# A change to a kernel

A Trainium2 kernel in raw Bass. Each change is traced through the code before it is run; then its result is given, and at the end why.

## The inputs

From the reference program:

~~~python
kernel_name = 'mk_lm_tower_d2_tok_ids1024_r4_f1807c'
~~~

The reference program's inputs, by name, type and shape:

~~~text
x: int32 [2, 1024]
L0_tok_emb: float32 [8000, 256]
L0_tok_Wq: float32 [256, 256]
L0_tok_bq: float32 [256]
L0_tok_Wk: float32 [256, 256]
L0_tok_bk: float32 [256]
L0_tok_Wv: float32 [256, 256]
L0_tok_bv: float32 [256]
L0_tok_Wo: float32 [256, 256]
L0_tok_bo: float32 [256]
L0_attn_Wq: float32 [256, 256]
L0_attn_bq: float32 [256]
L0_attn_Wk: float32 [256, 256]
L0_attn_bk: float32 [256]
L0_attn_Wv: float32 [256, 256]
L0_attn_bv: float32 [256]
L0_attn_Wo: float32 [256, 256]
L0_attn_bo: float32 [256]
L0_attn_Wqs: float32 [3, 16]
L0_attn_bqs: float32 [3]
L0_attn_Wks: float32 [3, 16]
L0_attn_bks: float32 [3]
L0_attn_Wvs: float32 [3, 16]
L0_attn_bvs: float32 [3]
L0_attn_temp: float32 []
L0_ffn_clip_x: float32 [1]
L0_ffn_clip_down: float32 [1]
L0_ffn_w_gate: float32 [704, 256]
L0_ffn_w_up: float32 [704, 256]
L0_ffn_w_down: float32 [256, 704]
L1_attn_norm_weight: float32 [256]
L1_attn_router_w: float32 [8, 256]
L1_attn_router_b: float32 [8]
L1_attn_w_hg: float32 [8, 512, 256]
L1_attn_w_out: float32 [8, 256, 256]
L1_ffn_Wqkv: float32 [6, 256, 3072]
L1_ffn_q_scale: float32 [6, 64]
L1_ffn_k_scale: float32 [6, 64]
L1_ffn_Wo: float32 [6, 1024, 256]
L1_ffn_ln_g: float32 [6, 256]
L1_ffn_ln_b: float32 [6, 256]
L1_ffn_W1: float32 [6, 256, 1364]
L1_ffn_b1: float32 [6, 1364]
L1_ffn_W2: float32 [6, 682, 256]
L1_ffn_b2: float32 [6, 256]
~~~

## The kernel

This version passes the check below. Parts that the changes do not touch are left out, as marked.

~~~python
from contextlib import ExitStack
import numpy as np
import concourse.bass as bass
from concourse import mybir
P = 128
D = 256
BATCH = 2
SEQ = 1024
TOK = BATCH * SEQ
TILES = TOK // P
QT = SEQ // P
DC = D // P
CH = 512
CHUNKS = TOK // CH
HEADS = 16
HD = D // HEADS
VOCAB = 8000
ITERS = BATCH * HEADS
VW = 32
# ... lines 20 to 27 left out
class Core:
    def __init__(self, nc, ctx, ins, out):
        self.nc, self.ctx, self.ins, self.out = nc, ctx, ins, out
        self.n = 0
    def sem(self, name):
        self.n += 1
        return self.nc.alloc_semaphore(name=f"{name}_{self.n}")
    def sb(self, ctx, name, shape, dt=F32):
        self.n += 1
        return ctx.enter_context(self.nc.sbuf_tensor(f"{name}_{self.n}", shape, dt))
def wait(eng, sem, value):
    if isinstance(value, int) and value <= 0:
# ... lines 40 to 46 stand in the diff
    qs, ks = at
    for blk in range(4):
# ... lines 49 to 55 stand in the diff
        idf = c.sb(ctx, "idf", [P, 2, TILES])
        row = c.sb(ctx, "row", [P, TILES], I32)
        XT = c.sb(ctx, "XT", [P, 2, DC, CH])
        wq = c.sb(ctx, "wq", [P, 2, DC, D])
        wv = c.sb(ctx, "wv", [P, DC, D])
        bqk = c.sb(ctx, "bqk", [P, 2, DC])
# ... lines 62 to 78 stand in the diff
                with nc.allow_non_contiguous_dma(reason="token ids, 8 KB once, and bias columns"):
                    sp.dma_start(ids[:, :], ins["x"].rearrange("b (t p) -> p (b t)", p=P)).then_inc(ids_loaded, 16)
                    sp.dma_start(c.ident[:, :], ins["identity"]).then_inc(ident_loaded, 16)
                    for i, name in enumerate(("q", "k")):
                        sp.dma_start(wq[:, i, :, :], ins[f"L0_tok_W{name}_T"].rearrange("(k p) n -> p k n", p=P)).then_inc(qk_loaded, 16)
                        sp.dma_start(bqk[:, i, :], ins[f"L0_tok_b{name}"].rearrange("(k p) -> p k", p=P)).then_inc(qk_loaded, 16)
                    sp.dma_start(wv[:, :, :], ins["L0_tok_Wv_T"].rearrange("(k p) n -> p k n", p=P)).then_inc(v_loaded, 16)
# ... lines 86 to 108 stand in the diff
                for t in range(TILES):
                    pool.indirect_dma_start(
                        out=c.X[:, t, :], out_offset=None, in_=ins["L0_tok_emb"],
                        in_offset=bass.IndirectOffsetOnAxis(ap=row[:, t:t + 1], axis=0)).then_inc(gathered[t // PAIR], 16)
            @block.tensor
            def _(pe):
                def turn(g):
# ... lines 116 to 119 left out
                    for i in range(PAIR):
                        for k in range(DC):
                            mm = pe.transpose(c.PS[:, g % 2, (PAIR * k + i) * P:(PAIR * k + i + 1) * P],
                                              c.X[:, PAIR * g + i, k * P:(k + 1) * P], c.ident[:, :])
                    mm.then_inc(turned, 1)
                def query_key(n):
                    ch, which, m = units[n]
# ... lines 127 to 129 left out
                    wait(pe, qk_high, n - 1)
                    for k in range(DC):
                        mm = pe.matmul(c.PS[:, 4 + n % 2, :], wq[:, which, k, m * P:(m + 1) * P], XT[:, ch % 2, k, :],
                                       start=(k == 0), stop=(k == DC - 1))
                    mm.then_inc(qk_done, 1)
# ... lines 135 to 147 left out
                for ch in range(CHUNKS):
                    for u in range(4):
                        query_key(4 * ch + u)
                        if u in (0, 2) and ch + 1 < CHUNKS:
# ... lines 152 to 155 left out
            def _(act):
                act.wait_ge(ident_loaded, 16)
                nothing = c.ident[:, :].rearrange("p (o f) -> p o f", o=1).to_broadcast([P, RING * SEQ // P, P])
                act.activation(qs[:, :, :].rearrange("p r (a f) -> p (r a) f", f=P), nothing, ACT.Copy, scale=0.0).then_inc(cleared, 1)
                act.activation(ks[:, :, :].rearrange("p r (a f) -> p (r a) f", f=P), nothing, ACT.Copy, scale=0.0).then_inc(cleared, 1)
                act.wait_ge(scaled, 1)
                for n, (ch, which, m) in enumerate(units):
                    bias = bqs[:, m:m + 1] if which == 0 else bqk[:, 1, m:m + 1]
# ... lines 164 to 172 stand in the diff
                dve.tensor_copy(idf[:, 0, :], ids[:, :]).then_inc(id_step, 1)
                dve.wait_ge(id_step, 1)
                dve.tensor_scalar(idf[:, 1, :], idf[:, 0, :], 0.0, float(VOCAB), ALU.is_lt, ALU.mult).then_inc(id_step, 1)
# ... lines 176 to 179 left out
                def take(g):
                    dve.wait_ge(turned, g + 1)
                    if g >= 4:
                        dve.wait_ge(qk_done, 4 * (g // 2 - 1))
                        dve.wait_ge(v_done, 2 * (g // 2 - 1))
                    at = (g % 2) * PAIR * P
                    dve.tensor_copy(XT[:, (g // 2) % 2, :, at:at + PAIR * P],
                                    c.PS[:, g % 2, :].rearrange("p (k t) -> p k t", k=DC)).then_inc(taken, 1)
# ... lines 188 to 194 stand in the diff
                    dve.tensor_tensor(V[:, b * HEADS:(b + 1) * HEADS, q:q + PAIR, 0:HD].rearrange("p h q d -> p q h d"),
                                      c.PS[:, 6 + g % 2, :].rearrange("p (q h d) -> p q h d", q=PAIR, h=HEADS),
                                      bv[:, :, :].rearrange("p (o h) d -> p o h d", o=1).to_broadcast([P, PAIR, HEADS, HD]), ALU.add).then_inc(v_out, 1)
                dve.memset(V[:, :, :, HD:HD + 1], 1.0)
                dve.memset(V[:, :, :, HD + 1:VW], 0.0)
# ... lines 200 to 206 left out
                for ch in range(CHUNKS):
                    for u in range(4):
                        if u in (1, 3) and ch + 1 < CHUNKS:
                            take(2 * ch + 2 + u // 2)
                        split(4 * ch + u)
                        if u in (1, 3):
                            add_bias(2 * ch + u // 2)
# ... lines 214 to 219 stand in the diff
def load_spin_weights(c, sp, s):
    ins, pre, loaded = c.ins, "L0_attn", s["loaded"]
    for i, name in enumerate(("q", "k")):
        sp.dma_start(s["wq"][:, i, :, :], ins[f"{pre}_W{name}_T"].rearrange("(k p) n -> p k n", p=P)).then_inc(loaded, 16)
        sp.dma_start(s["bqk"][:, i, :], ins[f"{pre}_b{name}"].rearrange("(k p) -> p k", p=P)).then_inc(loaded, 16)
    sp.dma_start(s["wv"][:, :, :], ins[f"{pre}_Wv_T"].rearrange("(k p) n -> p k n", p=P)).then_inc(loaded, 16)
    sp.dma_start(s["bv"][:, :, :], ins[f"{pre}_bv"].rearrange("(o h d) -> o h d", o=1, h=HEADS).to_broadcast([P, HEADS, HD])).then_inc(loaded, 16)
    sp.dma_start(s["factor"][:, :], ins[f"{pre}_temp"].rearrange("(o d) -> o d", o=1).to_broadcast([P, 1])).then_inc(loaded, 16)
    sp.dma_start(s["stacks"][:, :, :, :], ins["spin_w"].rearrange("s (k p) n -> p s k n", p=P)).then_inc(loaded, 16)
    sp.dma_start(s["sbias"][:, :], ins["spin_b"]).then_inc(loaded, 16)
    sp.dma_start(s["bqk"][:, 2, :], ins[f"{pre}_bv"].rearrange("(k p) -> p k", p=P)).then_inc(loaded, 16)
# ... lines 231 to 237 stand in the diff
        CT = c.sb(ctx, "CT", [P, 2, DC, PAIR * P])
        XT = c.sb(ctx, "XT", [P, 2, DC, CH])
        stats = c.sb(ctx, "stats", [P, TILES, 6])
        moments = c.sb(ctx, "moments", [P, TILES, 2])
        shifted = c.sb(ctx, "shifted", [P, TILES])
# ... lines 243 to 263 stand in the diff
        units = [(ch, which, m) for ch in range(CHUNKS) for which in range(2) for m in range(DC)]
# ... lines 265 to 270 stand in the diff
            @block.sync
            def _(sp):
# ... lines 273 to 304 stand in the diff
                pool.wait_ge(power_set, 1)
                for ch in range(CHUNKS):
# ... lines 307 to 312 left out
            def _(pe):
                def turn(kind, g):
                    at = turns.index((kind, g))
                    if at >= 2:
                        before, g2 = turns[at - 2]
                        pe.wait_ge(c_taken if before == "c" else x_taken, g2 + 1)
                    if kind == "x":
                        pe.wait_ge(normed, PAIR * g + PAIR)
                    for i in range(PAIR):
                        t = PAIR * g + i
                        for k in range(DC):
                            src = c.X[:, t, k * P:(k + 1) * P] if kind == "x" else context[:, t % QT, t // QT * D + k * P:t // QT * D + (k + 1) * P]
                            mm = pe.transpose(c.PS[:, at % 2, (PAIR * k + i) * P:(PAIR * k + i + 1) * P], src, c.ident[:, :])
                    mm.then_inc(c_turned if kind == "c" else x_turned, 1)
# ... lines 327 to 334 left out
                def query_key(n):
                    ch, which, m = units[n]
                    pe.wait_ge(x_taken, 2 * ch + 2)
                    wait(pe, qk_high, n - 1)
                    for k in range(DC):
                        mm = pe.matmul(c.PS[:, 4 + n % 2, :], s["wq"][:, which, k, m * P:(m + 1) * P], XT[:, ch % 2, k, :],
                                       start=(k == 0), stop=(k == DC - 1))
                    mm.then_inc(qk_done, 1)
# ... lines 343 to 360 left out
                    mm.then_inc(fold_done, 1)
                def spin(ch, i):
# ... lines 363 to 384 stand in the diff
                    out_projection(2 * ch)
                    out_projection(2 * ch + 1)
                out_chunk(0)
                out_chunk(1)
                pe.wait_ge(s["loaded"], 16 * SPIN_LOADS)
# ... lines 390 to 406 left out
            def _(act):
# ... lines 408 to 411 left out
                def take_x(g):
                    act.wait_ge(x_turned, g + 1)
                    if g >= 4:
                        ch = g // 2 - 2
                        act.wait_ge(qk_done, 4 * ch + 4)
# ... lines 417 to 419 left out
                    act.activation(XT[:, (g // 2) % 2, :, at:at + PAIR * P],
                                   c.PS[:, turn_bank("x", g), :].rearrange("p (k t) -> p k t", k=DC), ACT.Copy).then_inc(x_taken, 1)
                def take_query_key(n):
                    ch, which, m = units[n]
                    bias = bqs[:, m:m + 1] if which == 0 else s["bqk"][:, 1, m:m + 1]
# ... lines 425 to 443 stand in the diff
                take_x(1)
                take_context(4)
# ... lines 446 to 461 left out
            def _(dve):
                def add_output(g):
                    dve.wait_ge(projected, g + 1)
                    dve.tensor_tensor(c.H[:, PAIR * g:PAIR * g + PAIR, :], c.PS[:, 2, :].rearrange("p (t d) -> p t d", t=PAIR),
                                      w["bo"][:, :].rearrange("p (o d) -> p o d", o=1).to_broadcast([P, PAIR, D]), ALU.add).then_inc(added, 1)
                def count(ch):
                    for t in range(4 * ch, 4 * ch + 4):
                        dve.wait_ge(added, t // PAIR + 1)
                        dve.bn_stats(stats[:, t, :], c.H[:, t, :]).then_inc(counted, 1)
# ... lines 471 to 473 left out
                def norm(ch):
                    dve.wait_ge(rstd_ready, ch + 1)
                    for t in range(4 * ch, 4 * ch + 4):
                        dve.tensor_scalar(c.X[:, t, :], c.H[:, t, :], moments[:, t, 0:1], rstd[:, t:t + 1],
                                          ALU.subtract, ALU.mult).then_inc(normed, 1)
# ... lines 479 to 485 stand in the diff
                    dve.tensor_tensor(V[:, b * HEADS:(b + 1) * HEADS, q:q + PAIR, 0:HD].rearrange("p h q d -> p q h d"),
# ... lines 487 to 515 stand in the diff
                    count(ch)
                out_chunk(0)
                dve.wait_ge(s["loaded"], 16 * SPIN_LOADS)
# ... lines 519 to 530 left out
                norm(2)
                out_chunk(3)
                project_chunk(1)
# ... lines 534 to 539 stand in the diff
        V = c.sb(outer, "V", [P, ITERS, QT, VW])
        qs = c.sb(outer, "q_stack", [P, RING, SEQ], F32R)
        ks = c.sb(outer, "k_stack", [P, RING, SEQ], F32R)
        context = c.sb(outer, "context", [P, QT, ITERS * HD])
# ... lines 544 to 546 left out
        spin = outer.enter_context(ExitStack())
        s["wq"], s["wv"] = c.sb(spin, "spin_wq", [P, 2, DC, D]), c.sb(spin, "spin_wv", [P, DC, D])
        s["bqk"], s["bv"] = c.sb(spin, "spin_bqk", [P, 3, DC]), c.sb(spin, "spin_bv", [P, HEADS, HD])
        s["raw"] = c.sb(spin, "spin_raw", [P, 3, DC, D])
# ... lines 551 to 570 stand in the diff
    return m
def attend(c, V, qs, ks, scratch, loaded, context, rows, beside):
    nc = c.nc
    HALVES = SEQ // CH
    UNITS = HALVES * QT
    QUARTERS = 4
# ... lines 577 to 579 left out
    ctx = ExitStack()
    vh = c.sb(ctx, "v_head", [P, RING, QT, VW])
# ... lines 582 to 593 left out
    row_loaded = [c.sem(f"row_loaded{r}") for r in range(RING)]
# ... lines 595 to 609 left out
    def over_heads(eng, step, last, others):
        for t in range(RING):
# ... lines 612 to 614 left out
        with eng.Fori(1, ITERS // RING) as turn:
            for u in range(RING):
                step(turn * RING + u, u, turn)
        for t in range(ITERS // RING * RING, ITERS + last):
            if t in others:
                others[t](eng)
            step(t, t % RING, t // RING)
    def stage(t, u, turn, lag):
        if isinstance(t, int) and not 0 <= t - lag < ITERS:
            return None
        return t - lag, (u - lag) % RING, (turn if u >= lag else turn - 1)
    with nc.Block() as block:
        @block.sync
        def _(sp):
            def load(h):
                it, r, turn = h
                wait(sp, st_done, UNITS * (it - RING) + UNITS)
                stack_loads(c, sp, (qs, ks), scratch, it, r, rows, loaded)
            def place_row(h):
                it, r, turn = h
                sp.wait_ge(row_taken, it + 1)
                sp.dma_start(qs[P - 1:P, r, :].rearrange("o (a t) -> o a t", a=QT).bitcast(F32),
# ... lines 637 to 645 left out
        def _(pool):
            def take_values(h):
                it, r, turn = h
                wait(pool, pv_done, 2 * (it - RING) + 2)
                pool.tensor_copy(vh[:, r, :, :], V[:, bass.ds(it, 1), :, :].rearrange("p o q v -> p (o q) v")).then_inc(v_taken, 1)
# ... lines 651 to 656 left out
        def _(pe):
            def score_for_max(h, k):
                it, r, turn = h
                q, half = k // 2, k % 2
                if k == 0:
                    pe.wait_ge(loaded[r], 128 * turn + 128)
# ... lines 663 to 768 left out
        def _(act):
            def take_row(h):
                it, r, turn = h
                act.wait_ge(row_done, it + 1)
                if not isinstance(it, int) or it >= 2:
                    act.wait_ge(row_loaded[(r - 2) % RING], 16 * (turn if r >= 2 else turn - 1) + 16)
# ... lines 775 to 780 left out
            def exponential(h, k):
# ... lines 782 to 785 left out
                act.activation(probs[:, k // 2, (k % 2) * CH:(k % 2 + 1) * CH], ST(r, k), ACT.Exp).then_inc(exp_done, 1)
# ... lines 787 to 813 left out
        def _(dve):
            def maximum(h, k):
# ... lines 816 to 819 left out
                dve.tensor_reduce(maxima[:, k // 2, k % 2:k % 2 + 1], SM(r, k), AX.X, ALU.max).then_inc(sm_maxed, 1)
            def row_maxima(h):
# ... lines 822 to 824 left out
                dve.tensor_reduce(neg_max[:, r % 2, :], maxima[:, :, :], AX.X, ALU.max, negate=True).then_inc(max_ready, 1)
            def invert(h):
# ... lines 827 to 830 left out
                dve.reciprocal(recip[:, :].rearrange("p (c g o) -> p c g o", c=2, g=QUARTERS), view[:, :, :, HD:HD + 1]).then_inc(ctx_recip, 1)
            def finish(h):
# ... lines 833 to 836 left out
                by = recip[:, :].rearrange("p (c g o) -> p c g o", c=2, g=QUARTERS).to_broadcast([P, 2, QUARTERS, HD])
                dve.tensor_tensor(out, view[:, :, :, 0:HD], by, ALU.mult).then_inc(ctx_done, 1)
# ... lines 839 to 875 left out
IC = (INNER0 + P - 1) // P
# ... lines 877 to 882 left out
class QuantisedWeights:
    def __init__(self, c, ctx, shared):
# ... lines 885 to 899 left out
        self.cleared, self.loaded, self.biased = c.sem("ffn_cleared"), c.sem("ffn_loaded"), c.sem("h_biased")
# ... lines 901 to 903 left out
    def load(self, c, sp):
        full = IC - 1
        sp.wait_ge(self.cleared, 1)
        for w, name in enumerate(("L0_ffn_w_gate", "L0_ffn_w_up")):
            sp.dma_start(self.wide[:, w, 0:full, :], c.ins[name][0:full * P, :].rearrange("(j p) d -> p j d", p=P)).then_inc(self.loaded, 16)
            sp.dma_start(self.wide[0:INNER0 - full * P, w, full, :], c.ins[name][full * P:INNER0, :]).then_inc(self.loaded, 16)
        sp.dma_start(self.down[:, :, :], c.ins["L0_ffn_w_down"].rearrange("(m p) n -> p m n", p=P)).then_inc(self.loaded, 16)
        with c.nc.allow_non_contiguous_dma(reason="two clip factors"):
            for i, name in enumerate(("L0_ffn_clip_x", "L0_ffn_clip_down")):
                sp.dma_start(self.clips[:, i, 0:1], c.ins[name].rearrange("(o d) -> o d", o=1).to_broadcast([P, 1])).then_inc(self.loaded, 16)
# ... lines 914 to 917 left out
    def exponent(self, c, act):
        act.wait_ge(self.loaded, 16 * 7)
        act.activation(self.clips[:, :, 1], self.clips[:, :, 0], ACT.Exp, scale=-1.0).then_inc(self.clip_exp, 1)
    def round(self, c, dve):
        up, dsc, inv, clips = self.up_scale, self.dsc, self.inv, self.clips
        link = chained(dve, self.step)
        dve.wait_ge(self.loaded, 16 * 7)
        dve.tensor_reduce(up[:, :, :], self.wide[:, :, :, :], AX.X, ALU.max, apply_absolute_value=True).then_inc(self.step, 1)
        dve.tensor_reduce(dsc[:, 0, :], self.down[:, :, :], AX.X, ALU.max, apply_absolute_value=True).then_inc(self.step, 1)
# ... lines 927 to 942 left out
def join_outputs(c, context, wo, m):
    nc = c.nc
    gate_banks = [(w, j0, k) for w in range(2) for k in range(DC) for j0 in range(0, IC, 4)]
    with ExitStack() as ctx:
# ... lines 947 to 963 left out
        with nc.Block() as block:
# ... lines 965 to 1031 left out
            def _(act):
# ... lines 1033 to 1036 left out
                def take_gate(n):
# ... lines 1038 to 1040 left out
                    act.activation(m.gateT[:, w, k, at:end], c.PS[:, 4 + n % 2, 0:CH // 2].bitcast(BF16)[:, 0:end - at], ACT.Copy).then_inc(w_taken, 1)
# ... lines 1042 to 1053 left out
                for w in range(2):
                    act.activation(wq[:, w, :, :], m.wide[:, w, :, :], ACT.Copy, bias=-MAGIC).then_inc(w_rounded, 1)
                    take_context(2 + w)
                act.activation(dq[:, :, :], m.down[:, :, :], ACT.Copy, bias=-MAGIC).then_inc(w_rounded, 1)
# ... lines 1058 to 1070 left out
            def _(dve):
                def add_output(g):
                    dve.wait_ge(projected, g + 1)
                    at = slice(PAIR * g, PAIR * g + PAIR)
                    dve.tensor_tensor(c.H[:, at, :], c.PS[:, 2 + g % 2, :].rearrange("p (t d) -> p t d", t=PAIR), c.H[:, at, :], ALU.add).then_inc(added, 1)
                def count(ch):
                    for t in range(4 * ch, 4 * ch + 4):
                        dve.wait_ge(added, t // PAIR + 1)
                        dve.bn_stats(stats[:, t, :], c.H[:, t, :]).then_inc(counted, 1)
# ... lines 1080 to 1115 left out
def feed_forward(c, m, x):
    nc, ins = c.nc, c.ins
    E = EXPERTS
    with ExitStack() as ctx:
# ... lines 1120 to 1146 left out
        x_clipped, x_magic, x_rounded, x_turned, x_taken = c.sem("x_clipped"), c.sem("x_magic"), c.sem("x_rounded"), c.sem("x_turned"), c.sem("x_taken")
# ... lines 1148 to 1153 left out
        units = [(ch, j) for ch in range(CHUNKS) for j in range(IC)]
# ... lines 1155 to 1435 left out
def recurrence(c, x, spilled):
    nc = c.nc
    E = EXPERTS
    with ExitStack() as ctx:
# ... lines 1440 to 1453 left out
        mixed_in, multiplied, summed = c.sem("mixed_in"), c.sem("multiplied"), c.sem("summed")
# ... lines 1455 to 1458 left out
        units = [(b, k) for b in range(BATCH) for k in range(DC)]
# ... lines 1460 to 1462 left out
        with nc.Block() as block:
# ... lines 1464 to 1565 left out
            def _(dve):
                def mix(n):
                    b, o = units[n]
                    dst = x.mixed[:, b, :, :].rearrange("p k (w i) -> p k w i", w=2)[:, :, :, o * P:(o + 1) * P]
                    for e in range(E):
                        if n == 0:
                            dve.wait_ge(x.hg_loaded[e], 16)
                        src = x.whg[:, e, :, :].rearrange("p k (w i) -> p k w i", w=2)[:, :, :, o * P:(o + 1) * P]
# ... lines 1574 to 1616 left out
LIN = LH * LD
# ... lines 1618 to 1624 left out
GATE_AT = 64
def local_layers(c, spilled):
    nc, ins = c.nc, c.ins
    with ExitStack() as ctx:
        Y = c.X
        H = c.sb(ctx, "H_back", [P, TILES, D])
        V = c.sb(ctx, "V", [P, 2, LIN])
# ... lines 1632 to 1745 left out
        with nc.Block() as block:
            @block.sync
            def _(sp):
# ... lines 1749 to 1839 left out
                first = (0, 0, 0)
# ... lines 1841 to 1977 left out
            def _(pe):
# ... lines 1979 to 2017 left out
                def scores(tile, u):
                    n, j, ly = tile
                    first = j % QT == 0
# ... lines 2021 to 2162 left out
            def _(act):
# ... lines 2164 to 2177 left out
                def take_qk(tile, w, half):
# ... lines 2179 to 2184 left out
                    src = wide("qk"[w], half, j)
# ... lines 2186 to 2200 left out
                def take_k(tile, half):
# ... lines 2202 to 2204 left out
                    src = turned("kt", half, j).rearrange("p (i t) -> p i t", i=4)
# ... lines 2206 to 2224 left out
                def exponentials(tile, q):
# ... lines 2226 to 2228 left out
                    for i in range(4):
                        h = 4 * q + i
                        src = probs[:, h, :]
                        ins_ = act.activation(probs[:, h, :], src, ACT.Exp, bias=neg[:, h:h + 1], accum_out=psum_[:, h:h + 1])
                    ins_.then_inc(exp_done[q], 1)
                def gelu(tile, part):
# ... lines 2235 to 2242 left out
                    else:
                        act.activation(hg[:, 4, :], bank[:, 0:P], ACT.Gelu, bias=b1[:, W2C + 4:W2C + 5])
                        ins_ = act.activation(hg[0:TAIL1, 5, :], bank[GATE_AT:GATE_AT + TAIL1, 2 * P:3 * P], ACT.Gelu,
                                              bias=b1[GATE_AT:GATE_AT + TAIL1, W2C + 5:W2C + 6])
# ... lines 2247 to 2291 left out
            def _(dve):
# ... lines 2293 to 2338 left out
                def maxima(tile, q):
# ... lines 2340 to 2342 left out
                    src = probs[:, 4 * q:4 * q + 4, :]
# ... lines 2344 to 2480 left out
def program(nc, ins, out):
    with ExitStack() as ctx:
        c = Core(nc, ctx, ins, out)
        c.PS = ctx.enter_context(nc.psum_tensor("PS", [P, 8, CH], F32))
        c.ident = c.sb(ctx, "ident", [P, P])
        c.identb = c.sb(ctx, "identb", [P, P], BF16)
        c.X = c.sb(ctx, "X", [P, TILES, D])
        spilled = nc.dram_tensor("spilled", (P, TILES, D), F32, kind="Internal").ap()
        with ExitStack() as first:
            c.H = c.sb(first, "H", [P, TILES, D])
            shared = c.sb(first, "shared", [P, 6 * CH])
# ... lines 2492 to 2499 left out
def rotary_tables():
    half = np.arange(0, LD, 2, dtype=np.float32)
# ... lines 2502 to 2507 left out
    scale = base[None, :].astype(np.float64) ** power[:, None].astype(np.float64)
    scale = np.concatenate([scale, scale], -1)
# ... lines 2510 to 2512 left out
def layouts(inputs):
# ... lines 2514 to 2522 left out
    spin_w, spin_b = np.zeros((5, HEADS, HD, 3, 32), np.float32), np.zeros((3, 32, 5), np.float32)
    for s, (w, order) in enumerate((("q", (0, 1, 2)), ("k", (1, 2, 0)), ("k", (2, 0, 1)), ("v", (1, 2, 0)), ("v", (2, 0, 1)))):
        for comp, source in enumerate(order):
# ... lines 2526 to 2540 left out
    qs, ks = a["L1_ffn_q_scale"], a["L1_ffn_k_scale"]
# ... lines 2542 to 2559 left out
def kernel(**inputs):
# ... lines 2561 to 2564 left out
    ins = {k: nc.dram_tensor(f"in_{k}", v.shape, mybir.dt.from_np(v.dtype), kind="ExternalInput").ap()
# ... lines 2566 to 2570 left out
~~~

## The check

Each version is built for the chip and then run in the instruction-level simulator with its race detector on. The run must end, and the outputs must be finite and agree with the reference within bounds. A version can fail by a data race, a semaphore race, a deadlock, NaN or inf, wrong values, a read of memory that it has not written, or a refusal by the build. The simulator fills memory that was never written with NaN and refuses most reads of bytes that still belong to an earlier tile.

## Change 1, to the kernel above

~~~diff
--- before.py
+++ after.py
@@ -40,7 +40,8 @@
         return
     eng.wait_ge(sem, value)
 RING = 6
-EARLY = 5
+OUT_RING = 4
+EARLY = 2
 HPC = P // HD
 PAIR = 2
 def stack_loads(c, eng, at, scratch, it, r, rows, loaded):
@@ -49,7 +50,7 @@
         for dst, part in ((qs, blk // 2), (ks, 2 + blk % 2)):
             eng.dma_start(dst[32 * blk:32 * blk + rows, r, :].bitcast(F32),
                           scratch[part, bass.ds(it, 1), 0:rows, :].rearrange("o r s -> (o r) s")).then_inc(loaded[r], 16)
-def token_projections(c, V, qs, ks, scratch, loaded, w, spin_w):
+def token_projections(c, V, qs, ks, scratch, loaded, w, spin_w, stored):
     nc, ins = c.nc, c.ins
     with ExitStack() as ctx:
         ids = c.sb(ctx, "ids", [P, TILES], I32)
@@ -62,17 +63,16 @@
         bqs = c.sb(ctx, "bqs", [P, DC])
         bv = c.sb(ctx, "bv", [P, HEADS, HD])
         whole = c.sb(ctx, "whole", [P, 2, CH])
-        high = c.sb(ctx, "high", [P, 2, CH], F32R)
-        low = c.sb(ctx, "low", [P, 2, CH], F32R)
+        high, low = (c.H[:, 8 * i:8 * i + 8, :].rearrange("p t d -> p (t d)").rearrange("p (n t) -> p n t", n=OUT_RING).bitcast(F32R) for i in range(2))
         ids_loaded, ident_loaded, id_step = c.sem("ids_loaded"), c.sem("ident_loaded"), c.sem("id_step")
         qk_loaded, v_loaded, wo_loaded = c.sem("qk_loaded"), c.sem("v_loaded"), c.sem("wo_loaded")
         gathered = [c.sem(f"gathered{g}") for g in range(TILES // PAIR)]
         cleared, scaled, ident_ready = c.sem("cleared"), c.sem("scaled"), c.sem("identb_ready")
         turned, taken = c.sem("x_turned"), c.sem("x_taken")
         qk_done, qk_whole, qk_high, qk_low = c.sem("qk_done"), c.sem("qk_whole"), c.sem("qk_high"), c.sem("qk_low")
-        stored = [c.sem("stored0"), c.sem("stored1")]
         v_done, v_out = c.sem("v_done"), c.sem("v_out")
         units = [(ch, which, m) for ch in range(CHUNKS) for which in range(2) for m in range(DC)]
+        late = []
         with nc.Block() as block:
             @block.sync
             def _(sp):
@@ -86,23 +86,25 @@
                     sp.dma_start(bv[:, :, :], ins["L0_tok_bv"].rearrange("(o h d) -> o h d", o=1, h=HEADS).to_broadcast([P, HEADS, HD])).then_inc(v_loaded, 16)
                     load_output_weights(c, sp, "L0_tok", w, wo_loaded)
                     load_spin_weights(c, sp, spin_w)
-                for n, (ch, which, m) in enumerate(units):
+                def store(sp, n):
+                    ch, which, m = units[n]
                     b, off = ch // 2, (ch % 2) * CH
                     it0 = b * HEADS + m * HPC
                     for half, (src, ready) in enumerate(((high, qk_high), (low, qk_low))):
                         sp.wait_ge(ready, n + 1)
                         sp.dma_start(scratch[2 * which + half, it0:it0 + HPC, 0:HD, off:off + CH],
-                                     src[:, n % 2, :].bitcast(F32)).then_inc(stored[n % 2], 16)
-                    r = n - (len(units) - 1 - EARLY)
-                    if 0 <= r < EARLY:
+                                     src[:, n % OUT_RING, :].bitcast(F32)).then_inc(stored[n % OUT_RING], 16)
+                for n in range(len(units) - 1):
+                    store(sp, n)
+                    r = {9: 0, 11: 1}.get(n)
+                    if r is not None:
                         if r == 0:
                             sp.wait_ge(cleared, 3)
-                            for u in range(2):
-                                sp.wait_ge(stored[u], 32 * len(units) // 4)
+                            for u in range(OUT_RING):
+                                sp.wait_ge(stored[u], 16 * len(units) // OUT_RING)
                         stack_loads(c, sp, (qs, ks), scratch, r, r, HD, loaded)
-                for u in range(2):
-                    sp.wait_ge(stored[u], 32 * len(units) // 2)
                 sp.wait_ge(wo_loaded, 32)
+                late.append(lambda sp: store(sp, len(units) - 1))
             @block.gpsimd
             def _(pool):
                 pool.wait_ge(id_step, 4)
@@ -164,9 +166,9 @@
                     by = 0.25 if which == 0 else 1.0
                     act.wait_ge(qk_done, n + 1)
                     wait(act, qk_low, n - 1)
-                    wait(act, stored[n % 2], 32 * (n // 2))
+                    wait(act, stored[n % OUT_RING], 32 * (n // OUT_RING))
                     act.activation(whole[:, n % 2, :], c.PS[:, 4 + n % 2, :], ACT.Identity, bias=bias, scale=by).then_inc(qk_whole, 1)
-                    act.activation(high[:, n % 2, :], c.PS[:, 4 + n % 2, :], ACT.Identity, bias=bias, scale=by).then_inc(qk_high, 1)
+                    act.activation(high[:, n % OUT_RING, :], c.PS[:, 4 + n % 2, :], ACT.Identity, bias=bias, scale=by).then_inc(qk_high, 1)
             @block.vector
             def _(dve):
                 dve.wait_ge(ids_loaded, 16)
@@ -188,7 +190,7 @@
                 def split(n):
                     dve.wait_ge(qk_whole, n + 1)
                     dve.wait_ge(qk_high, n + 1)
-                    dve.tensor_tensor(low[:, n % 2, :], whole[:, n % 2, :], high[:, n % 2, :].bitcast(F32), ALU.subtract).then_inc(qk_low, 1)
+                    dve.tensor_tensor(low[:, n % OUT_RING, :], whole[:, n % 2, :], high[:, n % OUT_RING, :].bitcast(F32), ALU.subtract).then_inc(qk_low, 1)
                 def add_bias(g):
                     b, q = PAIR * g // QT, PAIR * g % QT
                     dve.wait_ge(v_done, g + 1)
@@ -214,6 +216,12 @@
                     if ch == 0:
                         dve.wait_ge(cleared, 2)
                         dve.memset(ks[96:P, :, :].bitcast(F32), 1.0).then_inc(cleared, 1)
+        def last_store(sp):
+            for store in late:
+                store(sp)
+            for u in range(OUT_RING):
+                sp.wait_ge(stored[u], 32 * len(units) // OUT_RING)
+        return last_store
 def load_output_weights(c, sp, pre, w, loaded):
     sp.dma_start(w["wo"][:, :, :], c.ins[f"{pre}_Wo_T"].rearrange("(k p) n -> p k n", p=P)).then_inc(loaded, 16)
     sp.dma_start(w["bo"][:, :], c.ins[f"{pre}_bo"].rearrange("(o d) -> o d", o=1).to_broadcast([P, D])).then_inc(loaded, 16)
@@ -231,7 +239,8 @@
     for i, name in enumerate(("q", "k", "v")):
         sp.dma_start(s["raw"][:, i, :, :], ins[f"{pre}_W{name}"].rearrange("(k p) n -> p k n", p=P)).then_inc(loaded, 16)
 SPIN_LOADS = 13
-def spin_projections(c, V, qs, ks, scratch, loaded, context, w, s, shared):
+SPIN_RING = 3
+def spin_projections(c, V, qs, ks, scratch, loaded, context, w, s, shared, stored):
     nc, ins = c.nc, c.ins
     spins = 5
     with ExitStack() as ctx:
@@ -243,21 +252,20 @@
         power = c.sb(ctx, "power", [P, TILES])
         rstd = c.sb(ctx, "rstd", [P, TILES])
         bqs = c.sb(ctx, "bqs", [P, DC])
-        whole, high, low = (shared[:, 2 * CH * i:2 * CH * (i + 1)].rearrange("p (n t) -> p n t", n=2) for i in range(3))
-        high, low = high.bitcast(F32R), low.bitcast(F32R)
+        whole = c.sb(ctx, "whole", [P, 2, CH])
+        high, low = (shared[:, SPIN_RING * CH * i:SPIN_RING * CH * (i + 1)].rearrange("p (n t) -> p n t", n=SPIN_RING).bitcast(F32R) for i in range(2))
         folded = c.sb(ctx, "folded", [P, spins, DC, 96])
         fold_bias = c.sb(ctx, "fold_bias", [96, spins])
         five = c.sb(ctx, "five", [96, spins, CH])
-        products = c.sb(ctx, "products", [96, 2, CH])
-        cross = c.sb(ctx, "cross", [96, CH])
         s_high = c.sb(ctx, "s_high", [96, 2, CH], F32R)
         s_low = c.sb(ctx, "s_low", [96, 2, CH], F32R)
+        last_high, last_low = (c.X[0:96, 4 * i:4 * i + 4, :].rearrange("p t d -> p (t d)").rearrange("p (n t) -> p n t", n=2).bitcast(F32R) for i in range(2))
         power_set, scaled, wo_loaded, empty_stored = c.sem("power_set"), c.sem("scaled"), c.sem("wo_loaded"), c.sem("empty_stored")
         c_turned, c_taken, projected, added = c.sem("c_turned"), c.sem("c_taken"), c.sem("projected"), c.sem("added")
         counted, moments_ready, shift_done, rstd_ready, normed = c.sem("counted"), c.sem("moments_ready"), c.sem("shift_done"), c.sem("rstd_ready"), c.sem("normed")
         x_turned, x_taken = c.sem("x_turned"), c.sem("x_taken")
         qk_done, qk_whole, qk_high, qk_low = c.sem("qk_done"), c.sem("qk_whole"), c.sem("qk_high"), c.sem("qk_low")
-        stored = [c.sem("stored0"), c.sem("stored1")]
+        late = []
         v_done, v_out, fold_done, fold_out = c.sem("v_done"), c.sem("v_out"), c.sem("fold_done"), c.sem("fold_out")
         spin_done, spin_out, multiplied, crossed = c.sem("spin_done"), c.sem("spin_out"), c.sem("multiplied"), c.sem("crossed")
         spin_high, spin_split, spin_stored = c.sem("spin_high"), c.sem("spin_split"), c.sem("spin_stored")
@@ -265,6 +273,8 @@
         origin = (0, 1, 1, 2, 2)
         turns = [("c", 0), ("c", 1), ("c", 2), ("c", 3), ("x", 0), ("x", 1), ("c", 4), ("c", 5),
                  ("x", 2), ("x", 3), ("c", 6), ("c", 7), ("x", 4), ("x", 5), ("x", 6), ("x", 7)]
+        def spin_parts(ch):
+            return (s_high, s_low) if ch + 1 < CHUNKS else (last_high, last_low)
         def turn_bank(kind, g):
             return turns.index((kind, g)) % 2
         with nc.Block() as block:
@@ -273,32 +283,39 @@
                 load_output_weights(c, sp, "L0_attn", w["next"], wo_loaded)
                 for part in range(4):
                     sp.dma_start(scratch[part, :, HD + 3, :].rearrange("(p a) s -> p a s", a=2), qs[HD:2 * HD, 0:2, :].bitcast(F32)).then_inc(empty_stored, 16)
-                for n, (ch, which, m) in enumerate(units):
+                def store(sp, n):
+                    ch, which, m = units[n]
                     b, off = ch // 2, (ch % 2) * CH
                     it0 = b * HEADS + m * HPC
                     for half, (src, ready) in enumerate(((high, qk_high), (low, qk_low))):
                         sp.wait_ge(ready, n + 1)
                         sp.dma_start(scratch[2 * which + half, it0:it0 + HPC, 0:HD, off:off + CH],
-                                     src[:, n % 2, :].bitcast(F32)).then_inc(stored[n % 2], 16)
-                    if n % 4 == 3:
-                        for which2 in range(2):
-                            sp.wait_ge(spin_split, 2 * ch + which2 + 1)
-                            for half, src in enumerate((s_high, s_low)):
-                                for comp in range(3):
-                                    sp.dma_start(scratch[2 * which2 + half, b * HEADS:(b + 1) * HEADS, HD + comp, off:off + CH],
-                                                 src[32 * comp:32 * comp + HEADS, which2, :].bitcast(F32)).then_inc(spin_stored, 16)
-                    r = n - (len(units) - 1 - EARLY)
-                    if 0 <= r < EARLY:
-                        if r == 0:
-                            sp.wait_ge(empty_stored, 64)
-                            sp.wait_ge(spin_stored, 16 * 12 * CHUNKS // 2)
-                            for u in range(2):
-                                sp.wait_ge(stored[u], 32 * len(units) // 4)
-                        stack_loads(c, sp, (qs, ks), scratch, r, r, HD + 4, loaded)
-                for u in range(2):
-                    sp.wait_ge(stored[u], 32 * len(units) // 2)
-                sp.wait_ge(spin_stored, 16 * 12 * CHUNKS)
+                                     src[:, n % SPIN_RING, :].bitcast(F32)).then_inc(stored[n % SPIN_RING], 16)
+                def store_spins(sp, ch, which):
+                    b, off = ch // 2, (ch % 2) * CH
+                    sp.wait_ge(spin_split, 2 * ch + which + 1)
+                    for half, src in enumerate(spin_parts(ch)):
+                        for comp in range(3):
+                            sp.dma_start(scratch[2 * which + half, b * HEADS:(b + 1) * HEADS, HD + comp, off:off + CH],
+                                         src[32 * comp:32 * comp + HEADS, which, :].bitcast(F32)).then_inc(spin_stored, 16)
+                for ch in range(CHUNKS):
+                    store(sp, 4 * ch)
+                    store_spins(sp, ch, 0)
+                    store(sp, 4 * ch + 1)
+                    store(sp, 4 * ch + 2)
+                    if ch == 2:
+                        sp.wait_ge(empty_stored, 64)
+                        sp.wait_ge(spin_stored, 16 * 12 * CHUNKS // 2)
+                        for u in range(SPIN_RING):
+                            sp.wait_ge(stored[u], 32 * len([n for n in range(len(units) // 2) if n % SPIN_RING == u]))
+                    if ch >= 2:
+                        stack_loads(c, sp, (qs, ks), scratch, ch - 2, ch - 2, HD + 4, loaded)
+                    if ch + 1 < CHUNKS:
+                        store_spins(sp, ch, 1)
+                        store(sp, 4 * ch + 3)
                 sp.wait_ge(wo_loaded, 32)
+                late.append(lambda sp: store_spins(sp, CHUNKS - 1, 1))
+                late.append(lambda sp: store(sp, len(units) - 1))
             @block.gpsimd
             def _(pool):
                 pool.memset(power[:, :], -0.5).then_inc(power_set, 1)
@@ -363,22 +380,24 @@
                     n = spins * ch + i
                     if n < 2:
                         pe.wait_ge(fold_out, 2 * spins)
+                    if i == 0:
+                        pe.wait_ge(x_taken, 2 * ch + 2)
                     wait(pe, spin_out, n - 1)
                     for k in range(DC):
                         mm = pe.matmul(c.PS[0:96, 6 + n % 2, :], folded[:, i, k, :], XT[:, ch % 2, k, :], start=(k == 0), stop=(k == DC - 1))
                     mm.then_inc(spin_done, 1)
                 def project_chunk(ch):
+                    spin(ch, 0)
                     query_key(4 * ch)
-                    spin(ch, 0)
+                    spin(ch, 1)
                     query_key(4 * ch + 1)
-                    spin(ch, 1)
+                    spin(ch, 2)
                     values(2 * ch)
+                    spin(ch, 3)
                     query_key(4 * ch + 2)
-                    spin(ch, 2)
+                    spin(ch, 4)
                     query_key(4 * ch + 3)
-                    spin(ch, 3)
                     values(2 * ch + 1)
-                    spin(ch, 4)
                 def out_chunk(ch):
                     turn("c", 2 * ch)
                     turn("c", 2 * ch + 1)
@@ -425,19 +444,24 @@
                     by = s["factor"][:, 0:1] if which == 0 else 1.0
                     act.wait_ge(qk_done, n + 1)
                     wait(act, qk_low, n - 1)
-                    wait(act, stored[n % 2], 32 * (n // 2))
+                    wait(act, stored[n % SPIN_RING], 32 * (n // SPIN_RING))
                     act.activation(whole[:, n % 2, :], c.PS[:, 4 + n % 2, :], ACT.Identity, bias=bias, scale=by).then_inc(qk_whole, 1)
-                    act.activation(high[:, n % 2, :], c.PS[:, 4 + n % 2, :], ACT.Identity, bias=bias, scale=by).then_inc(qk_high, 1)
+                    act.activation(high[:, n % SPIN_RING, :], c.PS[:, 4 + n % 2, :], ACT.Identity, bias=bias, scale=by).then_inc(qk_high, 1)
                 def take_spin(ch, i):
                     act.wait_ge(spin_done, spins * ch + i + 1)
-                    wait(act, spin_split, 2 * ch)
+                    wait(act, spin_split, 2 * ch if i else 2 * ch - 1)
                     act.activation(five[:, i, :], c.PS[0:96, 6 + (spins * ch + i) % 2, :], ACT.Identity,
                                    bias=fold_bias[:, i:i + 1], scale=s["factor"][0:96, 0:1] if i == 0 else 1.0).then_inc(spin_out, 1)
                 def project_chunk(ch):
-                    for i in range(4):
-                        take_query_key(4 * ch + i)
-                        take_spin(ch, i)
+                    take_spin(ch, 0)
+                    take_query_key(4 * ch)
+                    take_spin(ch, 1)
+                    take_query_key(4 * ch + 1)
+                    take_spin(ch, 2)
+                    take_spin(ch, 3)
+                    take_query_key(4 * ch + 2)
                     take_spin(ch, 4)
+                    take_query_key(4 * ch + 3)
                 for g in range(4):
                     take_context(g)
                 take_x(0)
@@ -479,7 +503,7 @@
                 def split(n):
                     dve.wait_ge(qk_whole, n + 1)
                     dve.wait_ge(qk_high, n + 1)
-                    dve.tensor_tensor(low[:, n % 2, :], whole[:, n % 2, :], high[:, n % 2, :].bitcast(F32), ALU.subtract).then_inc(qk_low, 1)
+                    dve.tensor_tensor(low[:, n % SPIN_RING, :], whole[:, n % 2, :], high[:, n % SPIN_RING, :].bitcast(F32), ALU.subtract).then_inc(qk_low, 1)
                 def add_bias(g):
                     b, q = PAIR * g // QT, PAIR * g % QT
                     dve.wait_ge(v_done, g + 1)
@@ -487,29 +511,33 @@
                                       c.PS[:, 3, :].rearrange("p (q h d) -> p q h d", q=PAIR, h=HEADS),
                                       s["bv"][:, :, :].rearrange("p (o h) d -> p o h d", o=1).to_broadcast([P, PAIR, HEADS, HD]), ALU.add).then_inc(v_out, 1)
                 def split_spins(ch, which, src):
-                    wait(dve, spin_stored, 16 * 12 * ch)
-                    dve.tensor_copy(s_high[:, which, :], src).then_inc(spin_high, 1)
+                    to_high, to_low = spin_parts(ch)
+                    if ch + 1 < CHUNKS:
+                        wait(dve, spin_stored, 16 * 12 * ch)
+                    else:
+                        dve.wait_ge(x_turned, 4)
+                    dve.tensor_copy(to_high[:, which, :], src).then_inc(spin_high, 1)
                     dve.wait_ge(spin_high, 2 * ch + which + 1)
-                    dve.tensor_tensor(s_low[:, which, :], src, s_high[:, which, :].bitcast(F32), ALU.subtract).then_inc(spin_split, 1)
+                    dve.tensor_tensor(to_low[:, which, :], src, to_high[:, which, :].bitcast(F32), ALU.subtract).then_inc(spin_split, 1)
                 def cross_products(ch):
                     dve.wait_ge(spin_out, spins * ch + 4)
-                    dve.tensor_tensor(products[:, 1, :], five[:, 2, :], five[:, 3, :], ALU.mult).then_inc(multiplied, 1)
+                    dve.tensor_tensor(five[:, 2, :], five[:, 2, :], five[:, 3, :], ALU.mult).then_inc(multiplied, 1)
                     dve.wait_ge(spin_out, spins * ch + 5)
-                    dve.tensor_tensor(products[:, 0, :], five[:, 1, :], five[:, 4, :], ALU.mult).then_inc(multiplied, 1)
+                    dve.tensor_tensor(five[:, 1, :], five[:, 1, :], five[:, 4, :], ALU.mult).then_inc(multiplied, 1)
                     dve.wait_ge(multiplied, 2 * ch + 2)
-                    dve.tensor_tensor(cross[:, :], products[:, 0, :], products[:, 1, :], ALU.subtract).then_inc(crossed, 1)
+                    dve.tensor_tensor(five[:, 1, :], five[:, 1, :], five[:, 2, :], ALU.subtract).then_inc(crossed, 1)
                     dve.wait_ge(crossed, ch + 1)
                 def project_chunk(ch):
-                    split(4 * ch)
                     dve.wait_ge(spin_out, spins * ch + 1)
                     split_spins(ch, 0, five[:, 0, :])
+                    split(4 * ch)
                     split(4 * ch + 1)
                     add_bias(2 * ch)
                     split(4 * ch + 2)
+                    cross_products(ch)
+                    split_spins(ch, 1, five[:, 1, :])
                     split(4 * ch + 3)
                     add_bias(2 * ch + 1)
-                    cross_products(ch)
-                    split_spins(ch, 1, cross[:, :])
                 def out_chunk(ch):
                     add_output(2 * ch)
                     add_output(2 * ch + 1)
@@ -534,6 +562,13 @@
                 norm(3)
                 project_chunk(2)
                 project_chunk(3)
+        def last_stores(sp):
+            for store in late:
+                store(sp)
+            for u in range(SPIN_RING):
+                sp.wait_ge(stored[u], 32 * len([n for n in range(len(units)) if n % SPIN_RING == u]))
+            sp.wait_ge(spin_stored, 16 * 12 * CHUNKS)
+        return last_stores
 def attentions(c, shared):
     nc = c.nc
     with ExitStack() as outer:
@@ -551,20 +586,22 @@
         s["stacks"], s["sbias"], s["factor"] = c.sb(spin, "spin_w", [P, 5, DC, 96]), c.sb(spin, "spin_b", [96, 5]), c.sb(spin, "factor", [P, 1])
         s["loaded"] = c.sem("spin_loaded")
         spin_loaded = [c.sem(f"spin_stack_loaded{r}") for r in range(RING)]
+        second_stored = [c.sem(f"spin_stored{u}") for u in range(SPIN_RING)]
         first = nc.dram_tensor("tok_qk", (4, ITERS, HD, SEQ), F32, kind="Internal").ap()
         second = nc.dram_tensor("spin_qk", (4, ITERS, HD + 4, SEQ), F32, kind="Internal").ap()
         with nc.cleanup_on_exit():
             loaded = [c.sem(f"stack_loaded{r}") for r in range(RING)]
-            token_projections(c, V, qs, ks, first, loaded, w, s)
-            attend(c, V, qs, ks, first, loaded, context, HD, {})
-            spin_projections(c, V, qs, ks, second, spin_loaded, context, w, s, shared)
+            first_stored = [c.sem(f"stored{u}") for u in range(OUT_RING)]
+            last_store = token_projections(c, V, qs, ks, first, loaded, w, s, first_stored)
+            attend(c, V, qs, ks, first, loaded, context, HD, {"sp": {0: last_store}})
+            last_stores = spin_projections(c, V, qs, ks, second, spin_loaded, context, w, s, shared, second_stored)
         spin.close()
         with nc.cleanup_on_exit():
             with ExitStack() as weights:
                 m = QuantisedWeights(c, weights, shared)
                 attend(c, V, qs, ks, second, spin_loaded, context, HD + 4, {
                     "pool": {0: lambda pool: m.clear(c, pool), RING - 1: lambda pool: m.add_bias(c, pool, w["next"]["bo"])},
-                    "sp": {RING - 1: lambda sp: m.load(c, sp)},
+                    "sp": {0: last_stores, RING - 1: lambda sp: m.load(c, sp)},
                     "act": {ITERS + 1: lambda act: m.exponent(c, act)},
                     "dve": {ITERS + 2: lambda dve: m.round(c, dve)}})
                 join_outputs(c, context, w["next"]["wo"], m)
~~~

### Trace

1. The diff, hunk by hunk.
 - `EARLY` goes from 5 to 2, and `OUT_RING = 4` is new.
 - `token_projections`: takes `stored`; `high`, `low` move into `c.H`, 4 slots each; `store(sp, n)` becomes a function, unit 15 goes to `late`, and the final waits move to the returned `last_store`.
 - Token act and vector: slots and waits use `n % OUT_RING`.
 - `spin_projections`: `whole` gets its own tile; `high`, `low` take 3 slots each of `shared`; `products`, `cross` go; `last_high`, `last_low` lie in `c.X[0:96, 0:8]`.
 - Spin sync: `store_spins` per component; unit 15 and the last spin store go to `late`; the waits move to `last_stores`.
 - Spin tensor, scalar and vector: a new order of spins and units; the cross product runs in place in `five`.
 - `attentions`: new semaphores, with both late functions run as `"sp": {0: ...}` in `attend`.

2. Token ring shapes. `c.H[:, 0:8, :]` is 8*256 = 2048 words, which is 4 slots of 512; the second half holds `low`. Act waits `stored[n % 4] >= 32 * (n // 4)`: unit 3 needs 0, unit 4 needs 32, unit 15 needs 96. Can a later store fill an earlier count? Unit 8 is stored only after `qk_high >= 9`, which follows act's wait for `stored[0] >= 64`, so both transfers of unit 4 have landed. The counts close.

3. Early loads. At n = 9 the queue waits `stored[u] >= 16*16//4 = 64` for four u, meaning units 0 to 7, all of batch 0. Heads 0 and 1 are then read from finished rows. `last_store` stores unit 15 from slot 3 and waits 128 on each semaphore. `c.H` outlives the token block, and its next printed writer is `add_output` in the spin block, after `attend`. The placement of loads from `EARLY` on is in lines left out.

4. Spin ring. Slots are 0 to 2; units per slot are 6, 5 and 5. Act waits 32*(n//3): unit 3 needs 32, unit 15 needs 160 on `stored[0]`. The ch == 2 wait uses units 0 to 7: counts 3, 3, 2, giving 96, 96, 64. Unit 8 on slot 2 is issued at ch = 2 only after act saw `stored[2] >= 64`. Units 9 and 10 are issued after 96 on slots 0 and 1. These counts close.

5. In-place products. `five[:, 1]` and `five[:, 2]` are overwritten after `spin_out >= 5*ch + 5`. The subtraction waits `multiplied >= 2*ch + 2`, then `crossed`. Act's next write of `five[:, 1]` needs `spin_split >= 2*(ch+1)`, which follows the last read. For i = 0 the bound is 2*ch - 1, enough because `split_spins(ch - 1, 0)` was the only reader of `five[:, 0]`. This closes.

6. Order of engines. PE runs s0, q0, s1, q1, s2, values, s3, q2, s4, q3. Act follows s0, q0, s1, q1, s2, s3, q2, s4, q3. Vector splits units 0 to 2, then cross products, then unit 3. Act on q3 waits `qk_low >= 4*ch + 2`, reached before the cross products. No cycle appears in these lines.

7. `last_high` in `c.X`. `dve.wait_ge(x_turned, 4)` covers groups 0 to 3, tiles 0 to 7, so the transposes have finished reading tiles 0 to 7. Chunk 3 of the spins no longer waits on `spin_stored`, since its buffers differ.

8. What was removed at the end of the spin block: `sp.wait_ge(spin_stored, 16 * 12 * CHUNKS)` = 768 and the `stored` waits. Inside the block the only remaining queue wait on `spin_stored` is 16*12*4//2 = 384, at ch == 2. Vector's `wait(dve, spin_stored, 16 * 12 * ch)` reaches at most 384, at ch = 2. Chunk 2's 12 stores and the first 6 of chunk 3 therefore leave the block with no wait on completion. The Trainium skill's DMA page says that only the completion semaphore orders a transfer, so the end of issue does not prove landing.

9. Which scope owns those semaphores? `spin_projections(...)` is called inside the first `with nc.cleanup_on_exit():`, and `spin_stored`, `spin_split`, `qk_high`, `qk_low` are allocated in it by `c.sem`. `last_stores` runs in the second `attend`, inside the second `with nc.cleanup_on_exit():`. The diff puts `second_stored` beside `spin_loaded`, before the first scope, but leaves the other four inside. Does anything wait for them before that scope ends? Only `wo_loaded` ends the sync stream. Cleanup of a scope has to clear its semaphores for reuse; the clear of `spin_stored` then meets increments of up to 18 transfers that no wait has ordered.

10. After that exit `last_stores` waits `spin_split >= 8`, `qk_high >= 16`, `qk_low >= 16` and `spin_stored >= 768`. Values cleared to 0 cannot reach these by their own increments, because the producers of `spin_split`, `qk_high` and `qk_low` finished in the earlier block, and for `spin_stored` at most 18 late plus 6 deferred transfers, 384 of 768, can still count; a reused number would be filled by other increments. A hang is the second outcome of the same fault. The first attention lacks this fault, since `last_store` runs in the scope that owns its semaphores.

11. Data in the same window. Chunk 2's `store_spins(sp, 2, 1)` reads `s_high`, `s_low`, whose tiles are released on return, and unit 14 reads slot 2 of `shared`, given to `QuantisedWeights`. `m.clear` on pool at step 0 has no wait on either; whether its bytes overlap lies in lines left out.

12. Weighing. Ring counts, shapes and in-place products hold. The certain weakness is that late waits and unfinished increments cross the end of the scope that owns the semaphores. The first point met is the cleanup against pending increments of `spin_stored`, before the later waits can hang and before any later write could race. What cleanup does exactly is not printed, so a hang remains the nearest alternative. The forecast is a semaphore race.

Verdict before the run: it fails with a semaphore race (chance of passing: 22 in 100).

### Result

The version failed with a semaphore race.

~~~text
SemaphoreRace: Pool (I-5444) clears semaphore 193:spin_stored_146 from 672 to 0 but is not ordered after these increments of it, which may then land after it:
  SP (I-4576) (incremented it to 400)
  SP (I-4577) (incremented it to 416)
  SP (I-4578) (incremented it to 432)
  SP (I-4579) (incremented it to 448)
  SP (I-4580) (incremented it to 464)
  SP (I-4581) (incremented it to 480)
  SP (I-4604) (incremented it to 496)
  SP (I-4605) (incremented it to 512)
~~~

## Trying a fix

Steps 8 and 9 name the fault: the clear from 672 belongs to `spin_stored_146`, the increments from 400 on to SP; the list looks cut at 512. Four semaphores must outlive the scope; sources released or reused (step 11) need waits for 672 and on `second_stored`.

~~~diff
--- before.py
+++ after.py
@@ -241,5 +241,5 @@
 SPIN_LOADS = 13
 SPIN_RING = 3
-def spin_projections(c, V, qs, ks, scratch, loaded, context, w, s, shared, stored):
+def spin_projections(c, V, qs, ks, scratch, loaded, context, w, s, shared, stored, kept):
     nc, ins = c.nc, c.ins
     spins = 5
@@ -265,9 +265,10 @@
         counted, moments_ready, shift_done, rstd_ready, normed = c.sem("counted"), c.sem("moments_ready"), c.sem("shift_done"), c.sem("rstd_ready"), c.sem("normed")
         x_turned, x_taken = c.sem("x_turned"), c.sem("x_taken")
-        qk_done, qk_whole, qk_high, qk_low = c.sem("qk_done"), c.sem("qk_whole"), c.sem("qk_high"), c.sem("qk_low")
+        qk_done, qk_whole = c.sem("qk_done"), c.sem("qk_whole")
+        qk_high, qk_low, spin_split, spin_stored = kept
         late = []
         v_done, v_out, fold_done, fold_out = c.sem("v_done"), c.sem("v_out"), c.sem("fold_done"), c.sem("fold_out")
         spin_done, spin_out, multiplied, crossed = c.sem("spin_done"), c.sem("spin_out"), c.sem("multiplied"), c.sem("crossed")
-        spin_high, spin_split, spin_stored = c.sem("spin_high"), c.sem("spin_split"), c.sem("spin_stored")
+        spin_high = c.sem("spin_high")
         units = [(ch, which, m) for ch in range(CHUNKS) for which in range(2) for m in range(DC)]
         origin = (0, 1, 1, 2, 2)
@@ -315,4 +316,5 @@
                         store(sp, 4 * ch + 3)
                 sp.wait_ge(wo_loaded, 32)
+                sp.wait_ge(spin_stored, 16 * 12 * CHUNKS - 16 * 6)
                 late.append(lambda sp: store_spins(sp, CHUNKS - 1, 1))
                 late.append(lambda sp: store(sp, len(units) - 1))
@@ -588,4 +590,5 @@
         spin_loaded = [c.sem(f"spin_stack_loaded{r}") for r in range(RING)]
         second_stored = [c.sem(f"spin_stored{u}") for u in range(SPIN_RING)]
+        kept = [c.sem(name) for name in ("qk_high", "qk_low", "spin_split", "spin_stored")]
         first = nc.dram_tensor("tok_qk", (4, ITERS, HD, SEQ), F32, kind="Internal").ap()
         second = nc.dram_tensor("spin_qk", (4, ITERS, HD + 4, SEQ), F32, kind="Internal").ap()
@@ -595,11 +598,15 @@
             last_store = token_projections(c, V, qs, ks, first, loaded, w, s, first_stored)
             attend(c, V, qs, ks, first, loaded, context, HD, {"sp": {0: last_store}})
-            last_stores = spin_projections(c, V, qs, ks, second, spin_loaded, context, w, s, shared, second_stored)
+            last_stores = spin_projections(c, V, qs, ks, second, spin_loaded, context, w, s, shared, second_stored, kept)
         spin.close()
         with nc.cleanup_on_exit():
             with ExitStack() as weights:
                 m = QuantisedWeights(c, weights, shared)
+                def clear_weights(pool):
+                    for u in range(SPIN_RING):
+                        pool.wait_ge(second_stored[u], 32 * len(range(u, 4 * CHUNKS, SPIN_RING)))
+                    m.clear(c, pool)
                 attend(c, V, qs, ks, second, spin_loaded, context, HD + 4, {
-                    "pool": {0: lambda pool: m.clear(c, pool), RING - 1: lambda pool: m.add_bias(c, pool, w["next"]["bo"])},
+                    "pool": {0: clear_weights, RING - 1: lambda pool: m.add_bias(c, pool, w["next"]["bo"])},
                     "sp": {0: last_stores, RING - 1: lambda sp: m.load(c, sp)},
                     "act": {ITERS + 1: lambda act: m.exponent(c, act)},
~~~

The first scope no longer clears the four semaphores, so 768, 16, 16 and 8 stay reachable. Before block end, 672 counts every spin store issued so far. Pool clears only after 192, 160 and 160, which cover all ring stores. Four longer-lived semaphores are a small risk against the 256 on the core, of which some are reserved. The larger risk is that left-out lines use `c.X` or `shared` earlier in the second attention, or run the late functions in another order. Chance of passing: 77 in 100.

The patched version passed the check.

In the patched version the first scope no longer clears `spin_stored`, and the wait for 672 in the block would by itself have put that clear after all 42 increments. The passing run bears out the cause, but it does not separate the two changes. With the wait alone, the late functions would still meet cleared counts, so the move of the four semaphores is needed for them. The version was not run on a chip. "need waits for 672 and on `second_stored`" goes too far: the overlap rests on left-out lines, and no run tested either wait alone. They may add more order than needed: part of the deferral is given up, as the block again waits for 42 spin transfers and Pool for every ring store.

## Why change 1 failed

The rule is the message's: a clear must be ordered after every earlier increment of its semaphore, which may otherwise land after it. Before the change, `sp.wait_ge(spin_stored, 16 * 12 * CHUNKS)` inside the spin block supplied that order, and the deferred wait no longer did so.

A chip would be harmed too (not run): after the clear at most 18 late plus 6 deferred transfers can count, 384 of 768, and `spin_split >= 8` likely starts again from 0. A hang follows unless reused numbers supply other increments.

The trace in hindsight. Steps 8 and 9 decided it.

Step 5 is false in one place: "`five[:, 1]` and `five[:, 2]` are overwritten after `spin_out >= 5*ch + 5`". The write of `five[:, 2]` follows `spin_out >= 5*ch + 4`; only the write of `five[:, 1]` follows the wait for 5*ch + 5. Step 1's "`store_spins` per component" is also wrong: one call takes a chunk and a `which`, and stores all three components of both halves.

Step 9's statement of what cleanup does was a guess, now settled by the message. Step 10's hang was not run; in the patched version the four semaphores outlive the first scope, so their counts carry over.

Step 11 rests on left-out lines. The patched version puts waits before the release of `s_high` and `s_low` and before `m.clear`, so its pass does not show whether those bytes overlap.

To carry over. When a wait for DMA completion is moved past the end of a `cleanup_on_exit` scope, check for each semaphore it names, and each that the deferred stores wait on, that it was allocated outside that scope, and count which increments no earlier wait covers.
